# A change to a kernel

A Trainium2 kernel in raw Bass. Each change is traced through the code before it is run; then its result is given, and at the end why.

## The inputs

From the reference program:

~~~python
kernel_name = 'mk_prb_d1_jaxref_r4_38b7f1'
~~~

The reference program's inputs, by name, type and shape:

~~~text
L0_attn_x: float32 [2, 2048, 256]
L0_attn_time_decay: float32 [256]
L0_attn_time_first: float32 [256]
L0_attn_key_w: float32 [256, 256]
L0_attn_value_w: float32 [256, 256]
L0_attn_recep_w: float32 [256, 256]
L0_attn_out_w: float32 [256, 256]
L0_ffn_gate_w: float32 [8, 256]
L0_ffn_gate_b: float32 [8]
L0_ffn_w1: float32 [8, 256, 256]
L0_ffn_b1: float32 [8, 256]
L0_ffn_w3: float32 [8, 256, 256]
L0_ffn_b3: float32 [8, 256]
L0_ffn_w2: float32 [8, 256, 256]
L0_ffn_b2: float32 [8, 256]
L0_ffn_ws1: float32 [512, 256]
L0_ffn_bs1: float32 [512]
L0_ffn_ws3: float32 [512, 256]
L0_ffn_bs3: float32 [512]
L0_ffn_ws2: float32 [256, 512]
L0_ffn_bs2: float32 [256]
~~~

## The kernel

This version passes the check below. Parts that the changes do not touch are left out, as marked.

~~~python
from contextlib import ExitStack
import concourse.bass as bass
from concourse import mybir
F32 = mybir.dt.float32
F32R = mybir.dt.float32r
BF16 = mybir.dt.bfloat16
F16 = mybir.dt.float16
I32 = mybir.dt.int32
ALU = mybir.AluOpType
ACT = mybir.ActivationFunctionType
AX_X = mybir.AxisListType.X
ds = bass.ds
P = 128
B, T, C = 2, 2048, 256
# ... lines 15 to 17 left out
KC = C // P
KS = SF // P
TIMES = 256
STEP = B * TIMES
NSTEP = T // TIMES
# ... lines 23 to 26 left out
TILES = TOK * TOPK // P + E - 1
# ... lines 28 to 30 left out
PIECE = 256
NPIECE = T // PIECE
PAIRS = TOPK * NT
BATCH = 8
# ... lines 35 to 52 left out
class Own:
    def __init__(self, eng, sem):
        self.eng, self.sem, self.n = eng, sem, 0
    def mark(self, ins):
        ins.then_inc(self.sem, 1)
# ... lines 58 to 60 left out
    def link(self, ins):
        self.mark(ins)
        self.wait()
class OwnIn:
    def __init__(self, eng, sem, at, per, done=0):
        self.eng, self.sem, self.base, self.per, self.n = eng, sem, at.i * per + done, per, 0
    def mark(self, ins):
        ins.then_inc(self.sem, 1)
# ... lines 69 to 71 left out
    def link(self, ins):
        self.mark(ins)
        self.wait()
    def close(self):
        assert self.n == self.per, (self.n, self.per)
def build(nc, x, decay, first, wvr, wo, gate_w, gate_b, w_all, w_first, b_all, ws13, bs1, bs3, ws2, out):
    xn_d = nc.dram_tensor("xn_rows", (TOK, C), F32, kind="Internal").ap()
    xT_d = nc.dram_tensor("xn_columns", (P, NSTEP, KC * STEP), F32, kind="Internal").ap()
    tab_d = nc.dram_tensor("mix_tables", (T // PIECE, P, 3, KC, PIECE), F32, kind="Internal").ap()
    nw_d = nc.dram_tensor("first_rows", (2 * E, 2 * FF), F32, kind="Internal").ap()
    y_d = nc.dram_tensor("expert_rows", (TILES * P, C), F32, kind="Internal").ap()
    with ExitStack() as kept:
        def sb(name, shape, dt, stack=kept, side=None):
            return stack.enter_context(nc.sbuf_tensor(name, shape, dt, side=side))
# ... lines 86 to 88 left out
        last_v = sb("last_v", [P, KC, STEP], F32)
        last_r = sb("last_r", [P, KC, STEP], F32)
        tile_tok = sb("tile_tok", [P, TILES], I32)
        tile_exp = sb("tile_exp", [P, TILES], I32)
        vec_tf = sb("vec_tf", [P, KC], F32)
# ... lines 94 to 102 stand in the diff
            lane_i = sb("lane_i", [P, P], I32, experts, "right")
            row_of1 = sb("row_of1", [P, E], I32, experts, "right")
# ... lines 105 to 111 stand in the diff
            vr_hi, vr_lo = (sb(f"vr_{s}", [P, KC, 2 * C], F32R) for s in ("hi", "lo"))
            col_hi0 = sb("col_hi0", [P, KC, STEP], F32R)
            col_lo0 = sb("col_lo0", [P, KC, STEP], F32R)
            vec_b1 = sb("vec_b1", [P, KS], F32)
            vec_b3 = sb("vec_b3", [P, KS], F32)
# ... lines 117 to 123 stand in the diff
            experts_sync, experts_gpsimd, experts_tensor, experts_scalar, experts_vector, over = run_experts(
                nc, kept, placed, xn_d, y_d, y, y_stored, firsts1, coef_stored, tab_d, vec_tf, vec_td, ident, tile_tok, tile_exp, w_hi, w_lo,
                        terms, (rows, rows_hi, gT, rows_b), (raw_vr, vr_hi, vr_lo), (col0, col_hi0, col_lo0),
                        [(vec_b1[:], bs1), (vec_b3[:], bs3),
# ... lines 128 to 134 stand in the diff
        with nc.Block() as block:
            @block.sync
            def _(sp):
                route_sync(sp)
# ... lines 139 to 154 left out
                mix_scalar(act)
            @block.vector
            def _(dve):
                route_vector(dve)
# ... lines 159 to 165 stand in the diff
        def bank(name, shape):
            return ctx.enter_context(nc.psum_tensor(name, shape, F32))
        def sem(name):
            return kept.enter_context(nc.semaphore(name))
        NN = 4
        MADE, BOTH, HIGH, LOW = 4, 4, 13, 4
        xT = [sb(f"xT{b}", [P, KC, STEP], F32) for b in range(NSTEP)]
# ... lines 173 to 181 left out
        w_parts = [w[:].rearrange("p e k n -> p (e k) n") for w in (w_hi, w_lo)]
# ... lines 183 to 191 left out
        GROUPS = [(0, 5), (5, NSTEP)]
# ... lines 193 to 202 left out
        before = sb("before", [P, P], BF16)
# ... lines 204 to 222 left out
        exp_f = sb("exp_f", [P, TILES], F32)
        slot_f = sb("slot_f", [P, TOPK, NT], F32)
        part_i = sb("part_i", [P, 2, PAIRS], I32)
        hot_in = [sb(f"hot_in{b}", [P, P, BATCH], F16) for b in range(2)]
        hot_tile = [sb(f"hot_tile{b}", [P, TILES, BATCH], F16) for b in range(2)]
        gated = [sb(f"gated{b}", [P, STEP], F32) for b in range(2)]
        hot_tok = [t[:].bitcast(F16)[:, 0:TILES * BATCH].rearrange("p (t b) -> p t b", b=BATCH) for t in gated]
        lane_b = sb("lane_b", [P, P, BATCH], F16)
        part_b = sb("part_b", [P, 2, PAIRS], F16)
        tok_b = sb("tok_b", [P, NT], F16)
        tok_i = sb("tok_i", [P, NT], I32)
# ... lines 234 to 239 stand in the diff
        ps_G = [bank(f"ps_G{b}", [P, STEP]) for b in range(2)]
        ps_place = ps_T[0][0][:, 0:E * NT]
        ps_total = ps_T[0][1][:, 0:E]
        ps_tok = ps_T[1][0][:, 0:TILES]
# ... lines 244 to 246 left out
        s_small = sem("s_small")
# ... lines 248 to 296 left out
        EARLY = GROUPS[0][1]
# ... lines 298 to 301 left out
        def store_columns(sp, i):
            sp.wait_ge(s_xT, i + 1)
            sp.dma_start(xT_d[:, i, :], xT[i][:].rearrange("p k n -> p (k n)")).then_inc(s_Tout, 16)
# ... lines 305 to 333 left out
        def split_lo(dve, i):
            dve.wait_ge(s_whi, i + 1)
            hi, lo = (w[:, i, 2 * FF if i < BOTH else 0:WALL] for w in w_parts)
            nc.vector.tensor_tensor(lo, lo.bitcast(F32), hi.bitcast(F32), ALU.subtract).then_inc(s_wlo, 1)
        def sync(sp):
# ... lines 339 to 363 left out
            sp.dma_start(raw_v, wvr.rearrange("(k p) n -> p k n", p=P)).then_inc(s_rawv, 16)
            for i in arriving:
                load_w(i)
        def gpsimd(pool):
# ... lines 368 to 380 left out
            nc.gpsimd.iota(lane_i[:], pattern=[[1, P]], base=0, channel_multiplier=0).then_inc(s_const, 1)
# ... lines 382 to 389 left out
            nc.gpsimd.memset(terms[:], 0.0).then_inc(s_terms, 1)
            pool.wait_ge(s_terms, 1)
            nc.gpsimd.memset(terms[:, :, 3 * E:3 * E + 2], 1.0).then_inc(s_terms, 1)
# ... lines 393 to 400 left out
        def scalar(act):
            def root(a):
                act.wait_ge(s_var, a.i + 1)
                nc.scalar.activation(std[a.buf(2)][:], mv[a.buf(2)][:, :, 1], ACT.Sqrt, bias=eps[:]).then_inc(s_std, 1)
            def logit(g):
                act.wait_ge(s_L, g + 1)
                at_least(act, s_LT, g - 1)
                nc.scalar.activation(gated[g % 2][:], ps_G[g % 2][:], ACT.Identity, bias=gb[:]).then_inc(s_Lg, 1)
            def norm(a):
# ... lines 410 to 412 left out
                for q in range(DQ, Q):
                    ins = nc.scalar.activation(xn[a.buf(NN)][:, q, 0:C], xin[a.i][:, q, :], ACT.Identity,
                                               scale=rstd[a.buf(2)][:, q:q + 1], bias=less[a.buf(2)][:, q:q + 1])
                ins.then_inc(s_xna, 1)
            def turned(a):
# ... lines 418 to 420 left out
                if a.i == 0:
                    act.wait_ge(s_small, 16 * (EARLY + 3))
                for g, (_, end) in enumerate(GROUPS):
# ... lines 424 to 430 left out
            act.dma_start(gw[:, :, P - ROWS:P - ROWS + E], gate_w).then_inc(s_small, 16)
            act.dma_start(vec_tf[:], first).then_inc(s_small, 16)
            act.dma_start(vec_td[:], decay).then_inc(s_small, 16)
            for j in range(EARLY):
                act.dma_start(gb[j * ROWS:j * ROWS + E, :], gate_b.rearrange("(n a) -> n a", a=1)).then_inc(s_small, 16)
# ... lines 436 to 442 left out
            nc.scalar.activation(before[:], before_f[:], ACT.Copy, scale=-1.0)
            nc.scalar.activation(minus[:], ident[:], ACT.Copy, scale=-1.0)
# ... lines 445 to 449 left out
            for i in range(2, NSTEP):
# ... lines 451 to 455 left out
                if i == 3:
                    act.wait_ge(s_lane, 1)
                    nc.scalar.activation(lane_b[:], lane[:, :, None].broadcast_to([P, P, BATCH]), ACT.Copy)
                if i == 6:
# ... lines 460 to 465 stand in the diff
            nc.scalar.activation(score[:], work[:], ACT.Exp).then_inc(s_exp, 1)
            act.wait_ge(s_second, 2)
            nc.scalar.activation(gates[:, 1, :], behind[:], ACT.Exp).then_inc(s_gate, 1)
            for i in range(MADE):
                made_hi(act, i)
# ... lines 471 to 476 stand in the diff
            act.wait_ge(s_terms, 3)
            for n in (0, 2):
                ins = nc.scalar.activation(terms[:, :, n * E:(n + 1) * E].bitcast(F32R), dense[:], ACT.Copy)
            ins.then_inc(s_terms, 1)
            for m in range(KC):
                act.wait_ge(s_lastmm, m + 1)
                nc.scalar.activation(last_v[:, m, :], ps_w[2 + m], ACT.Copy).then_inc(s_lastv, 1)
        def tensor(pe):
# ... lines 485 to 493 left out
            def gate(a):
                pe.wait_ge(s_xT, a.i + 1)
                g, (first, end) = next((g, span) for g, span in enumerate(GROUPS) if a.i < span[1])
# ... lines 497 to 505 left out
            def back(a):
                for g, (_, end) in enumerate(GROUPS):
# ... lines 508 to 517 left out
            pe.wait_ge(s_small, 16 * (EARLY + 3))
# ... lines 519 to 528 left out
            def less(i):
# ... lines 530 to 537 left out
                nc.tensor.matmul(ps_w[i % 4][0:rows, :], pick_e[:, e:e + 1].broadcast_to([P // 2, rows]), first_r[:],
# ... lines 539 to 551 left out
            for n in range(PAIRS // BATCH):
                pe.wait_ge(s_hot, n + 1)
                pe.wait_ge(s_hotd, n + 1)
                for g in range(BATCH):
                    mm = nc.tensor.matmul(ps_tok, hot_in[n % 2][:, :, g], hot_tok[n % 2][:, :, g],
# ... lines 557 to 563 left out
        def vector(dve):
            def constants():
                dve.wait_ge(s_const, 6)
                nc.vector.tensor_copy(row[:], row_i[:])
                nc.vector.tensor_copy(lane[:], lane_i[:]).then_inc(s_lane, 1)
# ... lines 569 to 572 left out
                nc.vector.tensor_scalar(row_of1[:], lane[:, 0:E], off127[:], None, ALU.add).then_inc(s_lane, 1)
                nc.vector.tensor_tensor(pick_e[:], ident[0:P // 2, 0:E], ident[0:P // 2, 32:32 + E], ALU.add)
            def more_constants():
                nc.vector.tensor_copy(tok_b[:], tok_i[:])
                nc.vector.tensor_copy(desc[:], desc_i[:])
# ... lines 578 to 583 stand in the diff
                dve.wait_ge(s_xin[a.i], 32)
                for q in range(Q):
                    ins = nc.vector.bn_stats(stats[a.buf(2)][:, q, :], xin[a.i][:, q, :])
                own.link(ins)
# ... lines 588 to 590 left out
                for q in range(Q):
                    ins = nc.vector.bn_aggr(mv[a.buf(2)][:, q, :], stats[a.buf(2)][:, q, :])
                ins.then_inc(s_var, 1)
            def norm(a):
# ... lines 595 to 597 left out
                own.link(nc.vector.reciprocal(rstd[a.buf(2)][:], std[a.buf(2)][:]))
# ... lines 599 to 603 left out
                for q in range(DQ):
                    ins = nc.vector.tensor_scalar(xn[a.buf(NN)][:, q, 0:C], xin[a.i][:, q, :],
                                                  mv[a.buf(2)][:, q, 0:1], rstd[a.buf(2)][:, q:q + 1],
                                                  ALU.subtract, ALU.mult)
                ins.then_inc(s_xn, 1)
# ... lines 609 to 621 left out
            more_constants()
            norm(At(0, 1, NSTEP))
            measure(At(0, 2, NSTEP))
            for i in range(2, NSTEP):
# ... lines 626 to 631 stand in the diff
            def choose(n, first_step, last_step):
                t = slice(first_step * Q, last_step * Q)
                count = (last_step - first_step) * Q
                def wide(ap):
                    return ap[:, :, None].broadcast_to([P, count, E])
                dve.wait_ge(s_Lc, n + 1)
                own.link(nc.vector.tensor_reduce(red[:, t], logits[:, t], AX_X, ALU.max))
                ins = nc.vector.tensor_tensor(work[:, t], logits[:, t], wide(red[:, t]), ALU.subtract)
                ins.then_inc(s_shift, 1)
                dve.wait_ge(s_shift, n + 1)
                own.link(nc.vector.scalar_tensor_tensor(
                    out=work2[:, t], in0=work[:, t], scalar=0.0,
                    in1=desc[:, None, :].broadcast_to([P, count, E]), op0=ALU.is_equal, op1=ALU.mult))
                own.link(nc.vector.tensor_reduce(red[:, t], work2[:, t], AX_X, ALU.max))
                own.link(nc.vector.tensor_tensor(hot[0][:, t], work2[:, t], wide(red[:, t]), ALU.is_equal))
                own.link(nc.vector.scalar_tensor_tensor(out=left[:, t], in0=hot[0][:, t], scalar=-3e38,
                                                        in1=work[:, t], op0=ALU.mult, op1=ALU.add))
                nc.vector.tensor_reduce(behind[:, t], left[:, t], AX_X, ALU.max).then_inc(s_second, 1)
                dve.wait_ge(s_second, n + 1)
                own.link(nc.vector.tensor_tensor(work2[:, t], left[:, t], wide(behind[:, t]), ALU.is_equal))
                own.link(nc.vector.tensor_tensor(work2[:, t], work2[:, t],
                                                 desc[:, None, :].broadcast_to([P, count, E]), ALU.mult))
                own.link(nc.vector.tensor_reduce(red[:, t], work2[:, t], AX_X, ALU.max))
                own.link(nc.vector.tensor_tensor(hot[1][:, t], work2[:, t], wide(red[:, t]), ALU.is_equal))
            def share():
                dve.wait_ge(s_exp, 1)
                own.mark(nc.vector.tensor_reduce(red[:], score[:], AX_X, ALU.add))
            def scaled():
                own.link(nc.vector.reciprocal(gates[:, 0, :], red[:]))
                own.link(nc.vector.tensor_tensor(score[:], score[:],
                                                 gates[:, 0, :][:, :, None].broadcast_to([P, NT, E]), ALU.mult))
            dve.wait_ge(s_xn, NSTEP)
            dve.wait_ge(s_firsts, 1)
            nc.vector.tensor_tensor(first_r[32:P // 2, :], w_neg[32:P // 2, :], first_r[32:P // 2, :].bitcast(F32),
                                    ALU.subtract).then_inc(s_firsts, 1)
            choose(0, 0, EARLY)
            take(len(GROUPS) - 1)
            choose(1, EARLY, NSTEP)
            own.link(nc.vector.tensor_tensor(mask[:], hot[0].rearrange("p j e -> p e j"),
                                             hot[1].rearrange("p j e -> p e j"), ALU.add))
            nc.vector.tensor_tensor_scan(out=upto[:].rearrange("p e j -> p (e j)"),
                                         data0=keep[:].rearrange("p e j -> p (e j)"),
                                         data1=mask[:].rearrange("p e j -> p (e j)"), initial=0.0,
                                         op0=ALU.mult, op1=ALU.add).then_inc(s_upto, 1)
# ... lines 676 to 678 left out
            own.link(nc.vector.tensor_scalar(ntile_i[:, 1:E + 1], ps_total, float(P - 1), float(P), ALU.add, ALU.max))
            own.link(nc.vector.tensor_scalar(ntile_i[:, 1:E + 1], ntile_i[:, 1:E + 1], 7, None, ALU.arith_shift_right))
            own.link(nc.vector.tensor_tensor_scan(out=bounds[:], data0=ones_f[:, 0:E + 1], data1=ntile_i[:],
                                                  initial=0.0, op0=ALU.mult, op1=ALU.add))
            dve.wait_ge(s_cnt, 2)
            own.link(nc.vector.scalar_tensor_tensor(out=place[:].rearrange("p j e -> p e j"),
                                                    in0=bounds[:, 0:E, None].broadcast_to([P, E, NT]),
                                                    scalar=float(P), in1=ps_place.rearrange("p (e j) -> p e j", e=E),
                                                    op0=ALU.mult, op1=ALU.add))
            own.link(nc.vector.tensor_tensor(spread[:], hots[:], place[:, None].broadcast_to([P, TOPK, NT, E]),
                                             ALU.mult))
            own.link(nc.vector.tensor_reduce(slot_f[:], spread[:], AX_X, ALU.add))
            own.link(nc.vector.tensor_scalar(slots[:], slot_f[:], 0.0, float(TILES * P - 1), ALU.max, ALU.min))
            own.mark(nc.vector.tensor_scalar(part_i[:, 0, :], slots[:].rearrange("p k j -> p (k j)"), 7, None,
                                             ALU.arith_shift_right))
            own.link(nc.vector.tensor_scalar(part_i[:, 1, :], slots[:].rearrange("p k j -> p (k j)"), P - 1, None,
# ... lines 695 to 700 stand in the diff
                    dve.wait_ge(s_hotd, n - 1)
                nc.vector.tensor_tensor(hot_tile[n % 2][:],
                                        part_b[:, 0, sl][:, None, :].broadcast_to([P, TILES, BATCH]),
                                        lane_b[:, 0:TILES, :], ALU.is_equal).then_inc(s_hott, 1)
                if n >= 2:
                    dve.wait_ge(s_hotmm, n - 1)
                nc.vector.tensor_tensor(hot_in[n % 2][:], part_b[:, 1, sl][:, None, :].broadcast_to([P, P, BATCH]),
# ... lines 708 to 710 left out
                nc.vector.tensor_tensor(hot_tok[n % 2], hot_tile[n % 2][:],
                                        tok_b[:, tj:tj + BATCH][:, None, :].broadcast_to([P, TILES, BATCH]),
                                        ALU.mult).then_inc(s_hotd, 1)
            dve.wait_ge(s_hotmm, PAIRS // BATCH)
            own.link(nc.vector.tensor_scalar(tok_f[:], ps_tok, float(TOK // 2), None, ALU.add))
            nc.vector.tensor_scalar(tile_tok[:], tok_f[:], 0.0, float(TOK - 1), ALU.max, ALU.min
                                    ).then_inc(s_tok, 1)
            own.link(nc.vector.tensor_tensor(
                tile_no[:, :, 0:E - 1], lane_b[:, 0:TILES, 0:E - 1],
                last_b[:, None, 0:E - 1].broadcast_to([P, TILES, E - 1]), ALU.is_ge))
            own.link(nc.vector.tensor_reduce(exp_f[:], tile_no[:, :, 0:E - 1], AX_X, ALU.add))
            own.link(nc.vector.tensor_copy(tile_exp[:], exp_f[:]))
# ... lines 723 to 728 left out
            nc.vector.tensor_tensor(terms[:, :, E:2 * E], dense[:], terms[:, :, 0:E], ALU.subtract
                                    ).then_inc(s_terms, 1)
            for i in range(LOW):
                split_lo(dve, i)
        return sync, gpsimd, tensor, scalar, vector, (s_tok, s_xout, s_terms, s_Tout, (s_wlo, s_lastv),
# ... lines 734 to 740 stand in the diff
        def bank(name, shape):
            return ctx.enter_context(nc.psum_tensor(name, shape, F32))
        def sem(name):
            return kept.enter_context(nc.semaphore(name))
# ... lines 745 to 754 stand in the diff
        act1 = sb("act1", [P, 2, FF], F32)
# ... lines 756 to 772 stand in the diff
        ps_y = [bank(f"ps_y{b}", [P, 2, C]) for b in range(2)]
        c_go = sem("c_go")
        c_gath = [sem(f"c_gath{b}") for b in range(NG)]
        c_tx = sem("c_tx")
# ... lines 777 to 784 left out
        c_y = sem("c_y")
# ... lines 786 to 793 left out
        c_rowsb = sem("c_rowsb")
        A_COLS, A_LOADS = 3, 12
        A_ZERO, A_ROWS, A_HI, A_LO = 13, 18, 22, 24
        c_vr = sem("c_vr")
# ... lines 798 to 811 stand in the diff
        t_coef = sem("t_coef")
        t_est = sem("t_est")
        def tiles(a):
            return 1 if a == 0 else 2
# ... lines 816 to 818 left out
        LAST_V = NPIECE - 1
        def sync(sp):
# ... lines 821 to 826 left out
            def store_decay(v):
                sp.wait_ge(t_exp, v + 1)
                sp.dma_start(tab_d[v:v + 1, :, 0:1].rearrange("o p n k t -> p (o n k t)"),
                             decay[:].rearrange("p k t -> p (k t)")).then_inc(t_est, 16)
# ... lines 831 to 835 left out
            for a in range(DUOS + 1):
# ... lines 837 to 839 left out
                if r == 2 and v < NPIECE:
                    store_decay(v)
                if r == (2 if v == NPIECE else 3) and 0 < v <= NPIECE:
# ... lines 843 to 847 left out
                if A_LOADS <= a < A_LOADS + len(loads):
                    sp.dma_start(*loads[a - A_LOADS]).then_inc(c_ld, 16)
                if a == A_ROWS:
                    sp.wait_ge(c_zero, 1)
                    for q in range(Q):
                        sp.dma_start(rows[TERMS * q:TERMS * q + 3 * E + 2, q, :], b_all).then_inc(c_rows, 16)
                if a == 4 * LAST_V + 1:
                    sp.wait_ge(t_sides, NPIECE)
                    sp.dma_start(raw_vr[:], wvr).then_inc(c_vr, 16)
                if a == 4 * LAST_V + 4:
                    assert (LAST_V - 1) % 2 == 0
                    sp.wait_ge(coef_stored, LAST_V * 16)
                    sp.dma_start(col0[:].rearrange("p k n -> p (k n)"), columns).then_inc(c_col, 16)
            sp.wait_ge(t_est, NPIECE * 16)
            sp.wait_ge(c_ld, len(loads) * 16)
        def gpsimd(pool):
            def gather(a):
# ... lines 865 to 867 left out
                for t in range(n):
                    pool.indirect_dma_start(
                        out=xg[b][:, t, :], out_offset=None, in_=xn_d[:, :],
                        in_offset=bass.IndirectOffsetOnAxis(ap=tile_tok[:, first_tile(a) + t:first_tile(a) + t + 1], axis=0)
                    ).then_inc(c_gath[b], 16)
            def denominator(v):
                own = OwnIn(pool, t_pool, At(0, v, NPIECE), 2)
                f = firsts[v % 2]
                pool.wait_ge(t_bb, v + 1)
                pool.wait_ge(t_exp_f, v + 1)
                at_least(pool, t_coef, v)
                own.link(nc.gpsimd.tensor_tensor(den[:], f[:, 0], s_b[:, :, 0:PIECE], ALU.mult))
                own.link(nc.gpsimd.tensor_tensor(den[:], den[:], f[:, 1], ALU.add))
                own.close()
                nc.gpsimd.tensor_scalar(den[:], den[:], 1e-6, 2.0, ALU.add, ALU.mult).then_inc(t_den, 1)
            def factors(v):
                f = firsts[v % 2]
                pool.wait_ge(t_rec, v + 1)
                nc.gpsimd.tensor_tensor(f, f, den[:, None].broadcast_to([P, 2, KC, PIECE]),
                                        ALU.mult).then_inc(t_coef, 1)
            def low_rows():
# ... lines 889 to 894 left out
                nc.gpsimd.tensor_tensor(rows_b[:], rows[:], rows_hi.bitcast(F32), ALU.add).then_inc(c_rowsb, 1)
            def cut(n, parts):
                raw, hi, lo = parts
                pool.wait_ge(c_whi, n + 1)
                nc.gpsimd.tensor_tensor(lo[:], raw[:], hi[:].bitcast(F32), ALU.subtract).then_inc(c_wlo, 1)
# ... lines 900 to 905 left out
            for a in range(DUOS):
# ... lines 907 to 912 left out
                    nc.gpsimd.iota(row32[:], pattern=[[0, 1]], base=0, channel_multiplier=1).then_inc(c_zero, 1)
                if a == A_LO:
                    low_rows()
                if r == 1 and v == NPIECE:
# ... lines 917 to 923 stand in the diff
                _, values = nc.values_load_multi_w_load_instructions(
                    tile_exp[0:1, first_tile(a):first_tile(a) + tiles(a)], engines=[mybir.EngineType.PE],
                    min_val=0, max_val=E - 1)
# ... lines 927 to 934 left out
            def three(out, hi, lo, e, cols, last):
                for k in range(KC):
                    for n, (x, w) in enumerate([(hi, w_hi), (hi, w_lo), (lo, w_hi)]):
# ... lines 938 to 957 left out
            def down(a, es):
# ... lines 959 to 962 left out
                for t in range(tiles(a)):
                    mm = three(ps_y[a % 2][:, t, :], h_hi[a % 2][:, t], h_lo[a % 2][:, t], es[t],
# ... lines 965 to 970 left out
            for i in range(NSTEP):
                mm = nc.tensor.transpose(ps_y[i // 4][:].rearrange("p t c -> p (t c)")[:, i % 4 * P:(i % 4 + 1) * P],
                                         terms[:, i * Q:(i + 1) * Q, :].rearrange("p q n -> p (q n)"), ident[:])
# ... lines 974 to 987 left out
            for a in range(DUOS):
                if a + 2 < DUOS:
                    es[a + 2] = experts(a + 2)
# ... lines 991 to 998 left out
        def scalar(act):
# ... lines 1000 to 1024 left out
            def halves(v):
                f = firsts[v % 2]
                act.wait_ge(t_dif, v + 1)
                at_least(act, coef_stored, (v - 1) * 16)
                at_least(act, t_est, v * 16)
                at_least(act, t_bb, v)
                nc.scalar.activation(f[:, 1], dif[:, 0], ACT.Relu, scale=-1.0)
                nc.scalar.activation(f[:, 0], dif[:, 0], ACT.Relu)
                nc.scalar.activation(decay[:], dif[:, 1], ACT.Relu).then_inc(t_sides, 1)
            def exps(v):
# ... lines 1035 to 1042 stand in the diff
            act.wait_ge(s_tok, 1)
            cut_x(0)
            for h in range(2):
                act.wait_ge(c_turn, h + 1)
# ... lines 1047 to 1050 left out
            def receptance(m):
                act.wait_ge(s_lastmm, KC + m + 1)
                nc.scalar.activation(last_r[:, m, :], ps_y[m][:].rearrange("p t c -> p (t c)"), ACT.Copy
# ... lines 1054 to 1057 left out
            for a in range(DUOS):
                v, r = divmod(a, 4)
                silu(a + 1)
                cut_h(a)
                cut_x(a + 3)
# ... lines 1063 to 1071 stand in the diff
                    result(a - 1)
                if r == 0 and 0 < v < NPIECE:
                    halves(v)
                if a == A_HI:
# ... lines 1076 to 1078 left out
                if a == DUOS - 4:
                    act.wait_ge(c_vr, 16)
                    nc.scalar.activation(vr[1][:], raw_vr[:], ACT.Copy).then_inc(c_whi, 1)
                if a == DUOS - 2:
                    act.wait_ge(c_col, 16)
                    nc.scalar.activation(col[1][:], col0[:], ACT.Copy).then_inc(c_whi, 1)
            result(DUOS - 1)
        def vector(dve):
            def cut_x(a):
# ... lines 1088 to 1092 left out
                nc.vector.tensor_tensor(x_lo[a % 2][:, 0:n], ps_x[:, 0:n], x_hi[a % 2][:, 0:n].bitcast(F32),
                                        ALU.subtract).then_inc(c_xlo, 1)
# ... lines 1095 to 1102 left out
            def cut_h(a):
                n = tiles(a)
                dve.wait_ge(c_hhi, a + 1)
                at_least(dve, c_y, a - 1)
                nc.vector.tensor_tensor(h_lo[a % 2][:, 0:n], ps_h[:, 0:n], h_hi[a % 2][:, 0:n].bitcast(F32),
# ... lines 1108 to 1117 stand in the diff
                                                       data1=zero[:].broadcast_to([P, PIECE]),
                                                       initial=s_p[:, c, 0:1], op0=ALU.add, op1=ALU.add)
                own.link(ins)
                own.close()
            def differences(v):
                at_least(dve, t_sides, v)
                for n, vec in enumerate((vec_tf, vec_td)):
                    for c in range(KC):
                        ins = nc.vector.scalar_tensor_tensor(out=dif[:, n, c, :], in0=s_p[:, c, 0:PIECE],
                                                             scalar=vec[:, c:c + 1], in1=s_p[:, c, 0:PIECE],
                                                             op0=ALU.add, op1=ALU.subtract)
                ins.then_inc(t_dif, 1)
            def scan_b(v):
                dve.wait_ge(t_exp, v + 1)
                if v > 0:
                    dve.wait_ge(t_den, v)
                    nc.vector.tensor_copy(s_b[:, :, 0:1], s_b[:, :, PIECE:PIECE + 1]).then_inc(t_carry, 1)
                    dve.wait_ge(t_carry, v + 1)
                for c in range(KC):
                    ins = nc.vector.tensor_tensor_scan(out=s_b[:, c, 1:PIECE + 1], data0=decay[:, c, :],
                                                       data1=one[:].broadcast_to([P, PIECE]), initial=s_b[:, c, 0:1],
                                                       op0=ALU.mult, op1=ALU.add)
                ins.then_inc(t_bb, 1)
            def invert(v, i):
                c, h = divmod(i, 2)
                part = den[:, c, h * (PIECE // 2):(h + 1) * (PIECE // 2)]
                dve.wait_ge(t_den, v + 1)
                ins = nc.vector.reciprocal(part, part)
                if i == 2 * KC - 1:
                    ins.then_inc(t_rec, 1)
            def low_mask():
                own = Own(dve, c_mask)
                dve.wait_ge(c_zero, 2)
                own.link(nc.vector.tensor_scalar(row32[:], row32[:], TERMS - 1, None, ALU.bitwise_and))
                nc.vector.tensor_scalar(is_lo[:, 0:1], row32[:], float(3 * E + 1), None, ALU.is_equal)
                own.link(nc.vector.tensor_scalar(is_lo[:, 1:2], row32[:], float(2 * E), None, ALU.is_ge))
                own.link(nc.vector.tensor_tensor(is_lo[:, 1:2], is_lo[:, 1:2], is_lo[:, 0:1], ALU.subtract))
# ... lines 1155 to 1169 stand in the diff
                split_lo(dve, i)
            hidden(0)
            cut_x(1)
            for i in range(7, 12):
                split_lo(dve, i)
            cut_x(2)
            for a in range(DUOS):
                v, r = divmod(a, 4)
                hidden(a + 1)
                if a == DUOS - 1:
                    dve.wait_ge(c_whi, 2)
                    nc.vector.tensor_tensor(col[2][:], col[0][:], col[1][:].bitcast(F32), ALU.subtract
                                            ).then_inc(c_wlo, 1)
                cut_h(a)
                cut_x(a + 3)
                if a < 2:
# ... lines 1186 to 1198 stand in the diff
                if r == 1:
                    if 0 < v < LAST_V:
                        grown(v + 1)
                    if 0 < v <= NPIECE:
                        invert(v - 1, 2)
                    if v == NPIECE:
                        invert(v - 1, 3)
                if r == 2:
                    if 0 < v < NPIECE:
                        scan_b(v)
                    if 0 < v < NPIECE:
                        invert(v - 1, 3)
                if r == 3 and v < LAST_V:
                    differences(v + 1)
                if a == A_ZERO + 2:
                    low_mask()
        return sync, gpsimd, tensor, scalar, vector, (c_y, c_yc, c_wlo, c_gT, c_rowsb, s_lastv, last_r)
def mix(nc, kept, over, x, xT_d, y_d, y_stored, coef_stored, tab_d, out, slots, gates, vr_hi, vr_lo, raw_s13, raw_o, raw_s2,
        col0, col_hi0, col_lo0, vec_b1, vec_b3, gT, rows_b, last_v):
    with ExitStack() as ctx:
        def sb(name, shape, dt):
            return ctx.enter_context(nc.sbuf_tensor(name, shape, dt))
        def bank(name, shape):
            return ctx.enter_context(nc.psum_tensor(name, shape, F32))
        def sem(name):
            return kept.enter_context(nc.semaphore(name))
        s13_hi, s13_lo = (sb(f"s13_{s}", [P, KC, 2 * SF], F32R) for s in ("hi", "lo"))
# ... lines 1226 to 1228 left out
        xT = [col0, sb("col1", [P, KC, STEP], F32)]
        x_hi = [col_hi0, sb("col_hi1", [P, KC, STEP], F32R)]
        x_lo = [col_lo0, sb("col_lo1", [P, KC, STEP], F32R)]
# ... lines 1232 to 1241 left out
        a_hi = sb("a_hi", [P, KC, STEP], F32R)
        a_lo = sb("a_lo", [P, KC, STEP], F32R)
        act1 = [sb(f"sact{b}", [P, STEP], F32) for b in range(2)]
        hid = [sb(f"shid{b}", [P, STEP], F32) for b in range(2)]
        s_hi = sb("s_hi", [P, KS, STEP], F32R)
        s_lo = sb("s_lo", [P, KS, STEP], F32R)
# ... lines 1248 to 1257 left out
        b_whi = sem("b_whi")
# ... lines 1259 to 1278 left out
        e_y, e_yc, e_wlo, e_gT, e_rows, s_lastv, last_r = over
# ... lines 1280 to 1291 left out
        def sync(sp):
            def load_cols(a):
                at_least(sp, b_xhi, a.i - 2)
                at_least(sp, b_xlo, a.i - 2)
                sp.dma_start(xT[a.buf(2)][:].rearrange("p k n -> p (k n)"),
                             xT_d[:, ds(a.i, 1), :].rearrange("p o n -> p (o n)")).then_inc(b_xT[a.buf(2)], 16)
# ... lines 1298 to 1316 left out
            def step(a, first, left):
                if isinstance(a.i, int) and a.i == 1:
                    sp.wait_ge(coef_stored, NPIECE * 16)
# ... lines 1320 to 1356 left out
        def tensor(pe):
# ... lines 1358 to 1361 left out
            def columns(out, hi, lo, n0, xh, xl):
# ... lines 1363 to 1435 left out
        def scalar(act):
# ... lines 1437 to 1440 left out
            def receive(a, left):
# ... lines 1442 to 1446 left out
                nc.scalar.activation(th[:].rearrange("p k b t -> p k (b t)"), (last_r if left == 1 else ps_r)[:], ACT.Tanh,
                                     scale=0.5).then_inc(b_tanh, 1)
# ... lines 1449 to 1484 left out
        def vector(dve):
            def wide(ap):
                return ap[:, :, None, :].broadcast_to([P, KC, B, TIMES])
            def time_mix(a, first, second, last):
# ... lines 1489 to 1497 left out
                for c in range(KC):
                    for b in range(B):
                        ins = nc.vector.tensor_tensor_scan(
                            out=sa[:, c * B + b, 1:TIMES + 1], data0=tab[:, 0, c, :], data1=v[:, c, b, :],
                            initial=sa[:, c * B + b, 0:1], op0=ALU.mult, op1=ALU.add)
# ... lines 1503 to 1522 left out
            def experts(a, g):
# ... lines 1524 to 1529 left out
                for q in (g % 2 * 2, g % 2 * 2 + 1):
                    ins = nc.vector.scalar_tensor_tensor(
# ... lines 1532 to 1534 left out
                if g % 2:
                    ins.then_inc(b_slot, 1)
# ... lines 1537 to 1542 left out
            def cut_x(a):
                dve.wait_ge(b_xhi, a.i)
                at_least(dve, b_z, a.i * KS - KS)
                nc.vector.tensor_tensor(x_lo[a.buf(2)][:], xT[a.buf(2)][:], x_hi[a.buf(2)][:].bitcast(F32),
                                        ALU.subtract).then_inc(b_xlo, 1)
            def cut_a(a):
                dve.wait_ge(b_ahi, a.i + 1)
                nc.vector.tensor_tensor(a_lo[:], rw[:].rearrange("p k b t -> p k (b t)"), a_hi[:].bitcast(F32),
                                        ALU.subtract).then_inc(b_alo, 1)
            def hidden(a, m):
# ... lines 1553 to 1555 left out
                nc.vector.scalar_tensor_tensor(out=hid[m % 2][:], in0=ps_w[m % 2 * 2 + 1][:],
                                               scalar=vec_b3[:, m:m + 1], in1=act1[m % 2][:],
                                               op0=ALU.add, op1=ALU.mult).then_inc(b_h, 1)
# ... lines 1559 to 1595 left out
            for n, (raw, hi, lo) in enumerate(splits):
                dve.wait_ge(b_whi, n + 1)
                nc.vector.tensor_tensor(lo[:], raw[:], hi[:].bitcast(F32), ALU.subtract).then_inc(b_wlo, 1)
# ... lines 1599 to 1602 left out
def kernel(**inputs):
# ... lines 1604 to 1614 left out
    bias = np.concatenate([get("L0_ffn_b1"), get("L0_ffn_b3")], axis=1)
# ... lines 1616 to 1639 left out
~~~

## The check

Each version is built for the chip and then run in the instruction-level simulator with its race detector on. The run must end, and the outputs must be finite and agree with the reference within bounds. A version can fail by a data race, a semaphore race, a deadlock, NaN or inf, wrong values, a read of memory that it has not written, or a refusal by the build. The simulator fills memory that was never written with NaN and refuses most reads of bytes that still belong to an earlier tile.

## Change 1, to the kernel above

~~~diff
--- before.py
+++ after.py
@@ -94,9 +94,16 @@
         vec_td = sb("vec_td", [P, KC], F32)
         y_stored = [kept.enter_context(nc.semaphore(f"y_stored{b}")) for b in range(2)]
         coef_stored = kept.enter_context(nc.semaphore("coef_stored"))
+        col0 = sb("col0", [P, KC, STEP], F32)
         with ExitStack() as experts:
             y = [sb(f"y{b}", [P, 2, C], F32, experts, "right") for b in range(2)]
-            firsts1 = sb("firsts1", [P, 2, KC, PIECE], F32, experts, "right")
+            decay_t = sb("decay_t", [P, KC, PIECE], F32, experts, "right")
+            s_p = sb("s_p", [P, KC, PIECE + 1], F32, experts, "right")
+            grow = sb("grow", [P, KC], F32, experts, "right")
+            feed = sb("feed", [P, KC], F32, experts, "right")
+            zero = sb("zero", [P, 1], F32, experts, "right")
+            ramp = tuple(kept.enter_context(nc.semaphore(f"t_{name}"))
+                         for name in ("own", "feed", "dif", "sides", "exp", "exp_f"))
             w_hi = sb("w_hi", [P, E, KC, WALL], F32R, experts, "right")
             w_lo = sb("w_lo", [P, E, KC, WALL], F32R, experts, "right")
             terms = sb("terms", [P, NT, TERMS], F32, experts, "right")
@@ -105,7 +112,7 @@
             minus = sb("minus", [P, P], F32R, experts, "right")
             route_sync, route_gpsimd, route_tensor, route_scalar, route_vector, placed = route(
                 nc, kept, x, first, decay, vec_tf, vec_td, gate_w, gate_b, w_all, w_first, nw_d, xn_d, xT_d, ident, slots, gates,
-                  tile_tok, tile_exp, w_hi, w_lo, terms, lane_i, row_of1, minus, wvr, last_v, last_r)
+                  tile_tok, tile_exp, w_hi, w_lo, terms, lane_i, row_of1, minus, wvr, last_v, last_r, (col0, decay_t, s_p, grow, feed, zero), ramp)
             raw_s13 = sb("raw_s13", [P, KC, 2 * SF], F32)
             raw_s2 = sb("raw_s2", [P, KS, C], F32)
             raw_o = sb("raw_o", [P, KC, C], F32)
@@ -117,7 +124,7 @@
             rows = sb("rows", [P, Q, C], F32)
             gT = sb("gT", [P, NSTEP, P], F32R)
             rows_b = sb("rows_b", [P, Q, C], F32R)
-            col0 = sb("col0", [P, KC, STEP], F32)
+            firsts1 = sb("firsts1", [P, 2, KC, PIECE], F32, experts, "right")
             raw_vr = sb("raw_vr", [P, KC, 2 * C], F32, experts, "right")
             assert NT * TERMS == Q * C
             rows_hi = terms[:].rearrange("p j n -> p (j n)").bitcast(F32R).rearrange("p (q c) -> p q c", q=Q)
@@ -128,7 +135,8 @@
                          (raw_s13[:], ws13.rearrange("(k p) n -> p k n", p=P)),
                          (raw_o[:], wo.rearrange("(k p) n -> p k n", p=P)),
                          (raw_s2[:], ws2.rearrange("(k p) n -> p k n", p=P))], b_all,
-                        wvr.rearrange("(k p) n -> p k n", p=P), xT_d[:, 0, :])
+                        wvr.rearrange("(k p) n -> p k n", p=P), xT_d[:, 0, :],
+                        (decay_t, s_p, grow, feed, zero), ramp)
         mix_sync, mix_gpsimd, mix_tensor, mix_scalar, mix_vector = mix(
             nc, kept, over, x, xT_d, y_d, y_stored, coef_stored, tab_d, out, slots, gates, vr_hi, vr_lo, raw_s13, raw_o, raw_s2,
             col0, col_hi0, col_lo0, vec_b1, vec_b3, gT, rows_b, last_v)
@@ -159,7 +167,7 @@
                 experts_vector(dve)
                 mix_vector(dve)
 def route(nc, kept, x, first, decay, vec_tf, vec_td, gate_w, gate_b, w_all, w_first, nw_d, xn_d, xT_d, ident, slots, gates,
-          tile_tok, tile_exp, w_hi, w_lo, terms, lane_i, row_of1, minus, wvr, last_v, last_r):
+          tile_tok, tile_exp, w_hi, w_lo, terms, lane_i, row_of1, minus, wvr, last_v, last_r, piece, ramp):
     with ExitStack() as ctx:
         def sb(name, shape, dt):
             return ctx.enter_context(nc.sbuf_tensor(name, shape, dt))
@@ -234,6 +242,10 @@
         row_i = sb("row_i", [P, 1], I32)
         row = sb("row", [P, 1], F32)
         tok_f = sb("tok_f", [P, TILES], F32)
+        first_f, first_decay, s_p, grow, feed, zero = piece
+        t_own, t_feed, t_dif, t_sides, t_exp, t_exp_f = ramp
+        f0 = first_f[:].rearrange("p k n -> p (k n)").rearrange("p (n k t) -> p n k t", n=2, k=KC)
+        dif0 = [t[:].rearrange("p a b -> p (a b)").bitcast(F32).rearrange("p (k t) -> p k t", k=KC) for t in hot_in]
         raw_v = xn[1][:].rearrange("p q c -> p (q c)")[:, 0:KC * 2 * C].rearrange("p (k n) -> p k n", k=KC)
         ps_T = [[bank(f"ps_T{b}{k}", [P, STEP]) for k in range(KC)] for b in range(2)]
         ps_L = [bank(f"ps_L{b}", [P, Q, P]) for b in range(2)]
@@ -460,6 +472,10 @@
                     act.wait_ge(s_neg, 1)
                     nc.scalar.activation(first_r[:], w_neg[:], ACT.Copy).then_inc(s_firsts, 1)
             turned(At(0, NSTEP - 1, NSTEP))
+            act.wait_ge(t_dif, 1)
+            nc.scalar.activation(f0[:, 1], dif0[0], ACT.Relu, scale=-1.0)
+            nc.scalar.activation(f0[:, 0], dif0[0], ACT.Relu)
+            nc.scalar.activation(first_decay[:], dif0[1], ACT.Relu).then_inc(t_sides, 1)
             logit(len(GROUPS) - 1)
             nc.scalar.activation(early[:], gb[:], ACT.Exp)
             act.wait_ge(s_shift, 2)
@@ -471,6 +487,12 @@
             for i in range(4):
                 made_lo(act, i)
                 split(MADE + i)
+            act.wait_ge(t_sides, 1)
+            nc.scalar.activation(first_decay[:], first_decay[:], ACT.Exp, scale=-1.0).then_inc(t_exp, 1)
+            act.wait_ge(t_feed, 2)
+            for c in range(KC):
+                nc.scalar.activation(f0[:, 0, c, :], f0[:, 0, c, :], ACT.Exp, scale=-1.0, bias=feed[:, c:c + 1])
+            nc.scalar.activation(f0[:, 1], f0[:, 1], ACT.Exp, scale=-1.0).then_inc(t_exp_f, 1)
             nc.scalar.activation(early[:], gb[:], ACT.Silu)
             for i in range(MADE + 4, HIGH):
                 split(i)
@@ -578,6 +600,28 @@
                 nc.vector.memset(keep[:], 1.0).then_inc(s_lane, 1)
                 dve.wait_ge(s_lane, 4)
                 nc.vector.memset(keep[:, :, 0:1], 0.0)
+                nc.vector.memset(zero[:], 0.0)
+                nc.vector.memset(s_p[:, :, 0:1], -10000.0)
+            def first_piece():
+                dve.wait_ge(s_small, 16 * (EARLY + 3))
+                nc.vector.tensor_scalar(feed[:], vec_td[:], -10000.0, None, ALU.add).then_inc(t_feed, 1)
+                nc.vector.tensor_scalar(grow[:], vec_td[:], 0.0, None, ALU.max).then_inc(t_own, 1)
+                dve.wait_ge(t_own, 1)
+                for c in range(KC):
+                    ins = nc.vector.tensor_tensor_scan(out=s_p[:, c, 1:PIECE + 1],
+                                                       data0=grow[:, c:c + 1].broadcast_to([P, PIECE]),
+                                                       data1=zero[:].broadcast_to([P, PIECE]),
+                                                       initial=s_p[:, c, 0:1], op0=ALU.add, op1=ALU.add)
+                ins.then_inc(t_own, 1)
+                dve.wait_ge(t_feed, 1)
+                nc.vector.tensor_scalar(feed[:], feed[:], 10000.0, 0.0, ALU.add, ALU.min).then_inc(t_feed, 1)
+                dve.wait_ge(t_own, 2)
+                for n, vec in enumerate((vec_tf, vec_td)):
+                    for c in range(KC):
+                        ins = nc.vector.scalar_tensor_tensor(out=dif0[n][:, c, :], in0=s_p[:, c, 0:PIECE],
+                                                             scalar=vec[:, c:c + 1], in1=s_p[:, c, 0:PIECE],
+                                                             op0=ALU.add, op1=ALU.subtract)
+                ins.then_inc(t_dif, 1)
             PER = 1
             def measure(a):
                 own = OwnIn(dve, s_stat, a, PER)
@@ -626,6 +670,7 @@
                 if i + 1 < NSTEP:
                     measure(At(0, i + 1, NSTEP))
                 norm(At(0, i, NSTEP))
+            first_piece()
             take(0)
             own = Own(dve, s_dve)
             own.n = NSTEP
@@ -695,6 +740,7 @@
                                              ALU.bitwise_and))
             own.mark(nc.vector.tensor_copy(last_b[:], bounds[:, 1:E + 1]))
             own.link(nc.vector.tensor_copy(part_b[:], part_i[:]))
+            dve.wait_ge(t_sides, 1)
             for n in range(PAIRS // BATCH):
                 sl = slice(n * BATCH, (n + 1) * BATCH)
                 if n >= 2:
@@ -734,7 +780,7 @@
                                                    (HIGH, LOW), (split_hi, split_lo, store_columns, less_first),
                                                    (s_lastmm, last_r, early_column))
 def run_experts(nc, kept, placed, xn_d, y_d, y, y_stored, firsts1, coef_stored, tab_d, vec_tf, vec_td, ident, tile_tok, tile_exp,
-                w_hi, w_lo, terms, bias, vr, col, loads, b_all, wvr, columns):
+                w_hi, w_lo, terms, bias, vr, col, loads, b_all, wvr, columns, piece, ramp):
     with ExitStack() as ctx:
         def sb(name, shape, dt):
             return ctx.enter_context(nc.sbuf_tensor(name, shape, dt))
@@ -745,10 +791,13 @@
         s_tok, s_xout, s_terms, s_Tout, (s_wlo, s_lastv), (HIGH, LOW), route_parts, (s_lastmm, last_r, early_column) = placed
         split_hi, split_lo, store_columns, less_first = route_parts
         raw_vr, col0 = vr[0], col[0]
+        decay, s_p, grow, feed, zero = piece
+        t_own, t_feed, t_dif, t_sides, t_exp, t_exp_f = ramp
         rows, rows_hi, gT, rows_b = bias
         row32 = sb("row32", [P, 1], I32)
         is_lo = sb("is_lo", [P, 3], F32)
         NG = 4
+        den = sb("den", [P, KC, PIECE], F32)
         xg = [sb(f"xg{b}", [P, 2, C], F32) for b in range(NG)]
         x_hi = [sb(f"x_hi{b}", [P, 2, KC, P], F32R) for b in range(2)]
         x_lo = [sb(f"x_lo{b}", [P, 2, KC, P], F32R) for b in range(2)]
@@ -756,17 +805,11 @@
         hid = sb("hid", [P, 2, FF], F32)
         h_hi = [sb(f"h_hi{b}", [P, 2, KC, P], F32R) for b in range(2)]
         h_lo = [sb(f"h_lo{b}", [P, 2, KC, P], F32R) for b in range(2)]
-        s_p = sb("s_p", [P, KC, PIECE + 1], F32)
         s_b = sb("s_b", [P, KC, PIECE + 1], F32)
-        grow = sb("grow", [P, KC], F32)
-        zero = sb("zero", [P, 1], F32)
         one = sb("one", [P, 1], F32)
-        feed = sb("feed", [P, KC], F32)
         dif = raw_vr[:].rearrange("p k n -> p (k n)").rearrange("p (n k t) -> p n k t", n=2, k=KC)
-        decay = sb("decay_t", [P, KC, PIECE], F32)
         firsts = [col0[:].rearrange("p k n -> p (k n)").rearrange("p (n k t) -> p n k t", n=2, k=KC),
                   firsts1[:]]
-        den = sb("den", [P, KC, PIECE], F32)
         ps_x = bank("ps_x", [P, 2, KC, P])
         ps_g = [bank(f"ps_g{b}", [P, 2, 2 * FF]) for b in range(2)]
         ps_h = bank("ps_h", [P, 2, KC, P])
@@ -798,14 +841,8 @@
         c_col = sem("c_col")
         c_whi = sem("c_whi")
         c_wlo = sem("c_wlo")
-        t_own = sem("t_own")
-        t_feed = sem("t_feed")
         t_pool = sem("t_pool")
-        t_dif = sem("t_dif")
         t_carry = sem("t_carry")
-        t_sides = sem("t_sides")
-        t_exp = sem("t_exp")
-        t_exp_f = sem("t_exp_f")
         t_bb = sem("t_bb")
         t_den = sem("t_den")
         t_rec = sem("t_rec")
@@ -917,7 +954,9 @@
                     cut(0, vr)
                 if r == (1 if v == NPIECE else 2) and 0 < v <= NPIECE:
                     factors(v - 1)
-                if r == 3 and v < NPIECE:
+                if a == 2:
+                    denominator(0)
+                if r == 3 and 0 < v < NPIECE:
                     denominator(v)
         def tensor(pe):
             def experts(a):
@@ -1035,8 +1074,6 @@
                 f = firsts[v % 2]
                 act.wait_ge(t_sides, v + 1)
                 nc.scalar.activation(decay[:], decay[:], ACT.Exp, scale=-1.0).then_inc(t_exp, 1)
-                if v == 0:
-                    act.wait_ge(t_feed, 2)
                 for c in range(KC):
                     nc.scalar.activation(f[:, 0, c, :], f[:, 0, c, :], ACT.Exp, scale=-1.0, bias=feed[:, c:c + 1])
                 nc.scalar.activation(f[:, 1], f[:, 1], ACT.Exp, scale=-1.0).then_inc(t_exp_f, 1)
@@ -1063,9 +1100,6 @@
                 if a == 0:
                     for m in range(KC):
                         receptance(m)
-                if a == 2:
-                    halves(0)
-                    exps(0)
                 if r == 1 and 0 < v < NPIECE:
                     exps(v)
                 if a > 0:
@@ -1108,10 +1142,7 @@
                                                ALU.subtract).then_inc(c_hlo, 1)
             def grown(v):
                 own = OwnIn(dve, t_own, At(0, v, NPIECE), 2)
-                if v == 0:
-                    own.n += 1
-                else:
-                    own.link(nc.vector.tensor_copy(s_p[:, :, 0:1], s_p[:, :, PIECE:PIECE + 1]))
+                own.link(nc.vector.tensor_copy(s_p[:, :, 0:1], s_p[:, :, PIECE:PIECE + 1]))
                 for c in range(KC):
                     ins = nc.vector.tensor_tensor_scan(out=s_p[:, c, 1:PIECE + 1],
                                                        data0=grow[:, c:c + 1].broadcast_to([P, PIECE]),
@@ -1155,15 +1186,8 @@
                 own.mark(nc.vector.tensor_scalar(is_lo[:, 2:3], is_lo[:, 1:2], -2.0, 1.0, ALU.mult, ALU.add))
             dve.wait_ge(s_tok, 1)
             dve.wait_ge(s_terms, 5)
-            nc.vector.memset(zero[:], 0.0)
             nc.vector.memset(one[:], 1.0)
             nc.vector.memset(s_b[:, :, 0:1], 0.0).then_inc(t_carry, 1)
-            nc.vector.memset(s_p[:, :, 0:1], -10000.0)
-            nc.vector.tensor_scalar(grow[:], vec_td[:], 0.0, None, ALU.max).then_inc(t_own, 1)
-            dve.wait_ge(t_own, 1)
-            nc.vector.tensor_scalar(feed[:], vec_td[:], -10000.0, None, ALU.add).then_inc(t_feed, 1)
-            dve.wait_ge(t_feed, 1)
-            nc.vector.tensor_scalar(feed[:], feed[:], 10000.0, 0.0, ALU.add, ALU.min).then_inc(t_feed, 1)
             dve.wait_ge(t_carry, 1)
             cut_x(0)
             for i in range(LOW, 7):
@@ -1186,13 +1210,10 @@
                     for i in range(12 + 2 * a, 14 + 2 * a):
                         split_lo(dve, i)
                 if a == 1:
-                    grown(0)
-                    differences(0)
+                    scan_b(0)
                 if a == 2:
                     dve.wait_ge(t_dif, 1)
                     grown(1)
-                if a == 3:
-                    scan_b(0)
                 if r == 0 and 0 < v <= NPIECE:
                     invert(v - 1, 0)
                     invert(v - 1, 1)
~~~

### Trace

1. Hunks in order.
- Allocation: `col0` moves ahead of the experts stack. `decay_t`, `s_p`, `grow`, `feed`, `zero` go to the right side, `firsts1` leaves that spot, and six `t_` semaphores form `ramp`.
- Calls: `route` and `run_experts` get the buffers and `ramp`. `firsts1` is allocated after `route`.
- Route views: `f0` over `col0`, `dif0` over `hot_in`.
- Route scalar: three Relu after `turned(NSTEP-1)`, then four Exp after the `made_lo` loop.
- Route vector: two memsets, `first_piece()` before `take(0)`, and a wait on `t_sides` before the hot loop.
- Experts: `den` moves ahead of `xg`. Semaphores and setup are removed. `denominator(0)` moves to a=2, `halves(0)`/`exps(0)` go, `grown` loses its v=0 case, `scan_b(0)` moves from a=3 to a=1, and `grown(0)`/`differences(0)` go.

2. View shapes. `hot_in[b]` is [128, 128, 8] in F16, so 1024 halves or 2048 bytes a partition. Bitcast to F32 that gives 512 = KC*PIECE = 2*256, and `dif0` splits exactly. `col0` holds KC*STEP = 1024 floats, and `n=2, k=2, t=256` is 1024. `f0` is the same view as `firsts[0]`, so bytes written in route are those the experts read. Names: `route` has an input called `decay`, but the tile is unpacked as `first_decay`, so `act.dma_start(vec_td[:], decay)` keeps its meaning. `run_experts` unpacks five items and is given five; `route` unpacks six and is given six.

3. Are the inputs of `first_piece` written? `vec_tf` and `vec_td` arrive by DMA on `s_small`, whose first group is gw, first, decay and EARLY copies of gate_b: EARLY+3 transfers. The wait is `16 * (EARLY + 3)`, the full count. If later transfers share the semaphore, ACT's own wait for the same value in `turned(0)` bears on it. `zero` and `s_p[:, :, 0:1]` are set in `more_constants()`, called before the norm loop.

4. VectorE read-after-write. The Trainium skill page on VectorE says the DRAIN does not make it safe. `feed` is written with `t_feed` 1 and rewritten only after `wait_ge(t_feed, 1)`. `grow` increments `t_own` to 1, the scan waits for 1, and its last instruction brings it to 2. The two memsets precede `grow` on the same FIFO engine, so the increment follows them. The `dif0` instructions wait for `t_own` 2. Nothing is read early here.

5. ACT side. It waits for `t_dif` 1 and reads `dif0[0]` twice and `dif0[1]` once, and the last instruction increments `t_sides`. The later in-place Exp waits for `t_sides` 1, which covers both `f0` writes too, being earlier on the same engine. `feed` is read after `t_feed` 2. Its only writer is then finished, so later `exps(v)` need no wait.

6. Does reuse of `hot_in` collide? DVE writes `hot_in[0]` at n=0 with no `s_hotmm` wait, but `dve.wait_ge(t_sides, 1)` stands before the loop. All three readers are done by that count. `tensor_tensor` into `hot_tile` touches other bytes.

7. Could the new waits form a cycle? ACT's `t_dif` wait needs DVE to reach `first_piece()`, which follows `norm(NSTEP-1)`; the `root` work for that norm belongs to the ACT step loop, ahead of the new wait, though its exact calls are omitted. `first_piece` itself needs only DMA. DVE's `t_sides` wait needs ACT past the three Relu, which need only `t_dif`. No edge runs back.

8. Counters across the join. Before: `t_own` 1 from `grow`, then 2 from the `grown(0)` scan. Now 2 from `first_piece`. `grown(1)` has base 1*2 = 2, its copy gives 3, its scan 4, and `close` sees n = 2. The last, v=7, has base 14 and ends at 16. `t_dif`: 1 from route, `differences(1)` at a=3 gives 2, and `halves(1)` at a=4 waits for 2. `t_sides`: route 1; `differences(1)` waits for at least 1, and `exps(1)` waits for 2. `t_exp` and `t_exp_f` start at 1 from route and serve `scan_b(0)`, `store_decay(0)` and `denominator(0)`.

9. Buffer reuse for piece 0 and 1. `decay` is overwritten by `halves(1)` after `t_est` 16 and `t_bb` 1, so the store and the scan are done. `s_p` is overwritten by `grown(1)` at a=2 after `t_dif` 1. `dif` (in `raw_vr`) is first written by `differences(1)`, with no earlier reader. `col0` reads by `factors(0)` wait for `t_rec` 1 as before.

10. Early `scan_b(0)` at a=1. `one` and `s_b[:, :, 0:1]` are set, with `t_carry` 1 waited on. `t_exp` is met by route ACT. It increments `t_bb` to 1. `denominator(0)` at Pool a=2 waits for that, for `t_exp_f` 1, and runs its links on `t_pool` base 0. Does Pool now block a gather that DVE needs first? DVE reaches its a=1 block after `cut_x(4)`. Formerly Pool at a=3 waited for DVE's a=3 block, behind `cut_x(6)`, so `gather(6)` was issued by Pool's a=3 trip. With one gather a trip, `gather(5)` is out by a=2, covering duo 4. `invert(0, 0)` at a=4 waits for `t_den` 1, and `scan_b(1)` at a=6 waits for `t_den` 1. Both follow.

11. Addresses. `col0` moves ahead of route's left buffers, which shift by 4096 bytes together with `raw_s13` through `rows_b`, so their overlap is unchanged. `row32` and `is_lo` drop 4096 relative to route. `den` then takes 2048 bytes, so `xg` through `h_lo` sit 2048 bytes lower relative to route's buffers. Could one land on a route buffer still being read? Scalar and vector begin the experts with `s_tok`. The gather's own waits and most route layouts are omitted, so this stays open. `den` is written only after `t_bb` 1, late in the sequence. `firsts1` is written at a=4, also late.

12. Space. The expert phase holds the same tensors as before. In the route phase `col0`, `decay_t`, `s_p` and the small ones come in and `firsts1` (4096) goes out: 4096 + 2048 + 2056 + 20 - 4096 = 4124 bytes more. Route's total includes omitted lines and cannot be formed. Moving `firsts1` out and placing `dif0` in `hot_in` limit the growth.

13. Values. Piece 0 uses the same expressions, constants and order as the removed code: -10000 start, `feed` clamped to 0, Relu with scale -1, Exp with bias `feed`. Finite and equal results follow.

14. Weighing. No certain fault appears. The riskiest new access is DVE's write of `hot_in` over `dif0`, closed by `dve.wait_ge(t_sides, 1)`. What remains is the unseen space total (H) and the shifted overlaps (B). The forecast is a pass.

Verdict before the run: it passes the check (chance of passing: 75 in 100).

### Result

The version failed with a data race.

~~~text
RaceCondition: Single-core race (core 0)
WRITE(s13_hi) without proper synchronization with prior op READ(den) which is Pool instruction #145, but this WRITE is only synchronized with Pool instructions through #143.
Prior Instruction I-878 :  PL TensorTensor wait:S[t_rec]>=8 out=[dt.float32@firsts1_set:[[1024, 128], [1, 1024]]] in=[dt.float32@firsts1_set:[[1024, 128], [1, 1024]], dt.float32@den_set:[[512, 128], [0, 2], [1, 512]]] op=AluOpType.mult  update:S[t_coef]++1
[cut]
~~~

## Trying a fix

The write of `s13_hi` is ordered after Pool through #143, but `den` is still read by #145. That prior instruction waits for `t_rec` 8, so it is `factors(7)`, issued at a=33. The cut message does not show the writer, likely ScalarE's copy in `mix`. `mix` allocates `s13_hi` first, where `run_experts` began. The moved line `den = sb(...)` now follows only `row32` and `is_lo`, putting `den` under `s13_hi`; before, it was allocated last. `result(DUOS - 1)` does not order ScalarE after `factors(7)`. Step 11 compared `den` with route's buffers alone. A repair must order ScalarE's mix after this read. Waiting for all of `coef_stored` keeps the layout and also covers the last table store from the moved `firsts1`; that store likely follows `t_coef` 8.

~~~diff
--- before.py
+++ after.py
@@ -1118,4 +1118,5 @@
                     nc.scalar.activation(col[1][:], col0[:], ACT.Copy).then_inc(c_whi, 1)
             result(DUOS - 1)
+            act.wait_ge(coef_stored, NPIECE * 16)
         def vector(dve):
             def cut_x(a):
~~~

The eighth table store reads what `factors(7)` wrote, so its completion orders ScalarE after the last read of `den`. `split` products in `lo` wait for `b_whi` and inherit that order. The count is the final 128, used by mix already, and no space changes. The store needs nothing of ScalarE after `result(DUOS - 1)`, so no cycle is expected. A different writer of `s13_hi`, or another mix buffer over a moved tile, could still race. Chance of passing: 77 in 100.

The patched version passed the check.

The run confirms that ordering ScalarE after the last table store ends the reported race; the patched version was not run on a chip. The patch cures the fault but adds more order than the reported race needs. A wait for `t_coef` at `NPIECE` would cover `den`, whereas this one also waits for the store's completion. That the store follows `t_coef` was guessed from left-out lines, and no run tested the protection claimed for `firsts1`. The engine that writes `s13_hi` is not printed either; the pass shows only that the write is on ScalarE or ordered after it. The sentence that a repair must order ScalarE is too strict: allocating `den` at the end of the stack again could also take it from under `s13_hi`.

## Why change 1 failed

Tensors of two phases may share bytes only if every write of the later phase to those bytes is ordered after every access of the earlier phase to them; leaving an allocation stack orders no engine. That follows from the message and the code. Before the change no wait ordered the write of `s13_hi` after `factors(7)`: `den` simply lay elsewhere. The Trainium skill's overview calls unsynchronized concurrent access to one memory a real hazard, so a chip could compute wrong factors; not run.

The trace in hindsight. Step 11 went wrong. It asked of the moved tensors only "Could one land on a route buffer still being read?" and dismissed the new tile with "`den` is written only after `t_bb` 1, late in the sequence". That speaks only of the phase before; it says nothing of what is written over `den` in the next one. No step set the experts' left stack against `mix`, where `s13_hi, s13_lo` are printed as the first allocations. The return tuple `(c_y, c_yc, c_wlo, c_gT, c_rowsb, s_lastv, last_r)`, without `t_coef`, was printed too.

Step 14 therefore ranked the wrong access as riskiest and left the shifted overlaps as an unchecked remainder. Step 10's "one gather a trip" rests on no printed line. The counters in step 8 hold, but they say nothing of who uses the bytes next.

To carry over. When a change reorders allocations in a stack that a later phase reuses, find the later tensor on each moved tile's bytes and check that its writes are ordered, directly or through other waits, after the last accesses to the moved tile, not only that the moved tile itself is first used after the phase before it.
